# A change to a kernel

A Trainium2 kernel in raw Bass. Each change is traced through the code before it is run; then its result is given, and at the end why.

## The inputs

From the reference program:

~~~python
kernel_name = 'mk_macaron_d4_jaxref_r8_d9d932'
~~~

The reference program's inputs, by name, type and shape:

~~~text
L0_attn_x: float32 [4, 512, 128]
L0_attn_qkv_w: float32 [384, 128]
L0_attn_qkv_b: float32 [384]
L0_attn_proj_w: float32 [128, 128]
L0_attn_proj_b: float32 [128]
L0_attn_rel_pos_emb: float32 [255, 128]
L0_ffn_gate_w: float32 [8, 128]
L0_ffn_w1: float32 [8, 128, 512]
L0_ffn_b1: float32 [8, 512]
L0_ffn_w2: float32 [8, 512, 128]
L0_ffn_b2: float32 [8, 128]
L1_attn_Wq1: float32 [64, 128]
L1_attn_Wk1: float32 [64, 128]
L1_attn_Wq2: float32 [128, 128]
L1_attn_Wk2: float32 [128, 128]
L1_attn_Wv: float32 [128, 128]
L1_attn_Wo: float32 [128, 128]
L1_attn_bo: float32 [128]
L1_ffn_gate_weight: float32 [8, 128]
L1_ffn_w_gate: float32 [8, 64, 128]
L1_ffn_w_up: float32 [8, 64, 128]
L1_ffn_w_down: float32 [8, 128, 64]
L1_ffn_ws_gate: float32 [128, 128]
L1_ffn_ws_up: float32 [128, 128]
L1_ffn_ws_down: float32 [128, 128]
L2_attn_W_in: float32 [128, 256]
L2_attn_b_in: float32 [256]
L2_attn_W_out: float32 [128, 128]
L2_attn_b_out: float32 [128]
L2_ffn_w_gate: float32 [8, 128]
L2_ffn_w_in: float32 [8, 512, 128]
L2_ffn_w_out: float32 [8, 128, 512]
L3_attn_ln_gamma: float32 [128]
L3_attn_ln_beta: float32 [128]
L3_attn_W_qkv: float32 [384, 128]
L3_attn_b_qkv: float32 [384]
L3_attn_W_out: float32 [128, 128]
L3_attn_b_out: float32 [128]
L3_ffn_wg: float32 [128, 8]
L3_ffn_w1: float32 [8, 128, 512]
L3_ffn_b1: float32 [8, 512]
L3_ffn_w2: float32 [8, 512, 128]
L3_ffn_b2: float32 [8, 128]
~~~

## The kernel

This version passes the check below. Parts that the changes do not touch are left out, as marked.

~~~python
from contextlib import ExitStack
import concourse.bass as bass
from concourse import mybir
from concourse.bass import IndirectOffsetOnAxis
F32 = mybir.dt.float32
BF16 = mybir.dt.bfloat16
F16 = mybir.dt.float16
U32 = mybir.dt.uint32
ALU = mybir.AluOpType
ACT = mybir.ActivationFunctionType
AX = mybir.AxisListType.X
P = 128
B, T, D = 4, 512, 128
TOKENS = B * T
TILES = TOKENS // P
GROUP = T // P
E = 8
HID = 512
CH = HID // P
HEADS, HD = 16, 8
# ... lines 21 to 26 left out
def semaphores(g, name):
    def sem(n):
        g.spent.append((name, g.nc.alloc_semaphore(f"{name}_{n}")))
        return g.spent[-1][1]
    return sem
def clear_semaphores(g, kept=()):
# ... lines 33 to 38 stand in the diff
        self.rstd, self.xn = sem("ln_rstd"), sem("ln_rows")
        self.xnt_psum, self.xnt = sem("ln_rows_transposed"), sem("ln_columns")
        self.twice = twice
        self.gate = gate
        if gate is not None:
            self.logits_psum, self.logits = sem("ln_logits_psum"), sem("ln_logits")
        if twice:
            self.inner_var, self.affine = sem("ln_inner_var"), sem("ln_affine")
# ... lines 47 to 67 left out
def ln_rows(g, v, s, b, src=None):
    src = g.x if src is None else src
    v.wait_ge(s.rstd, b + 1)
    for i in range(GROUP * b, GROUP * (b + 1)):
        g.nc.vector.tensor_scalar(g.xn[:, i, 0:D], src[:, i, 0:D], g.moments[:, i, 0:1],
                                  g.rstd[:, i:i + 1], ALU.subtract, ALU.mult).then_inc(s.xn, 1)
class TwofoldNorm:
    def __init__(self, g, sb, s):
        self.g, self.s = g, s
        self.var, self.rstd = sb("ln_var_pair", [P, 2, TILES]), sb("ln_rstd_pair", [P, 2, TILES])
        self.factor, self.shift = sb("ln_factor", [P, TILES]), sb("ln_shift", [P, TILES])
# ... lines 79 to 88 left out
    def roots(self, pool, b):
# ... lines 90 to 92 left out
        g.nc.gpsimd.tensor_tensor(self.rstd[:, :, cols], self.var[:, :, cols],
                                  g.neg_half[:, None, cols].to_broadcast([P, 2, GROUP]), ALU.pow).then_inc(s.rstd, 1)
    def rows(self, v, b):
        g, nc, s, cols = self.g, self.g.nc, self.s, slice(GROUP * b, GROUP * (b + 1))
        v.wait_ge(s.rstd, b + 1)
        for i in range(GROUP * b, GROUP * (b + 1)):
            nc.vector.tensor_scalar(g.xn[:, i, 0:D], g.x[:, i, :], g.moments[:, i, 0:1], self.rstd[:, 1, i:i + 1],
                                    ALU.subtract, ALU.mult).then_inc(s.xn, 1)
# ... lines 101 to 103 left out
    def residual(self, act, b):
        g, s = self.g, self.s
        act.wait_ge(s.xn, GROUP * (b + 1))
# ... lines 107 to 110 left out
def ln_transpose(g, pe, s, b, bank, one_bank=False):
    pe.wait_ge(s.xn, GROUP * (b + 1))
    if one_bank and b >= 1:
        pe.wait_ge(s.xnt if s.gate is None else s.logits, b)
# ... lines 115 to 151 left out
def write_untaken(g, queue, mixtures):
    for n in mixtures:
        rows = g.dispatched[n]
        queue.dma_start(rows.rearrange("(p j) d -> p j d", p=P),
                        g.untaken[:, None, :].to_broadcast([P, rows.shape[0] // P, D + 1])).then_inc(g.untaken_written[n], 16)
def zero_returned(g, queue, half):
    rows = g.returned[half * TOKENS:(half + 1) * TOKENS, :]
    queue.dma_start(rows.rearrange("(p j) d -> p j d", p=P),
                    g.untaken[:, None, 0:D].to_broadcast([P, TILES, D])).then_inc(g.returned_zeroed, 16)
class Lead:
    def __init__(self, g, beside, routing):
        sem = semaphores(g, "setup")
        self.g, self.beside, self.routing = g, beside, routing
        self.loaded = [sem(f"x_loaded{b}") for b in range(B)]
        self.small_loaded, self.made, self.ident_made = sem("small_loaded"), sem("made"), sem("ident_made")
        self.masked, self.numbered = sem("masks"), sem("rows_numbered")
        self.ln = LayerNormSems(sem, gate=g.gates[:, 0, :])
        self.rank_bank = g.bank[4:8]
        self.steps = 0
    def sync(self, sp):
        g = self.g
        for b in range(B):
            sp.dma_start(g.x[:, GROUP * b:GROUP * (b + 1), :],
                         g.a["x"][b * T:(b + 1) * T, :].rearrange("(i p) d -> p i d", p=P)).then_inc(self.loaded[b], 16)
# ... lines 176 to 201 left out
    def scalar(self, act):
        g = self.g
        act.wait_ge(self.masked, 6)
        g.nc.scalar.copy(g.xn[:, :, D], g.token[:, 0:TILES]).then_inc(self.numbered, 1)
# ... lines 206 to 208 left out
    def vector(self, v):
        g, nc, ln, routing = self.g, self.g.nc, self.ln, self.routing
# ... lines 211 to 217 left out
        for b in range(B):
            v.wait_ge(self.loaded[b], 16)
# ... lines 220 to 224 left out
        for b in range(B + 1):
            if b < B:
                v.wait_ge(ln.logits, b + 1)
                routing.choose(v, 0, b)
            if b >= 1:
                routing.place(v, 0, GROUP * (b - 1), GROUP, self.rank_bank[b - 1])
        self.beside.sum_heads(v)
    def after(self, pool, ins):
        self.steps += 1
        ins.then_inc(self.masked, 1)
        pool.wait_ge(self.masked, self.steps)
    def gpsimd(self, pool):
        g, nc, beside = self.g, self.g.nc, self.beside
        after = lambda ins: self.after(pool, ins)
        nc.gpsimd.memset(g.ident[:], 0.0).then_inc(self.ident_made, 1)
        pool.wait_ge(self.ident_made, 1)
        nc.gpsimd.affine_select(out=g.ident[:], in_=g.ident[:], compare_op=ALU.not_equal, fill=1.0,
                                base=0, pattern=[[-1, P]], channel_multiplier=1).then_inc(self.ident_made, 1)
        pool.wait_ge(self.ident_made, 2)
        after(nc.gpsimd.tensor_copy(g.identb[:], g.ident[:]))
        after(nc.gpsimd.tensor_copy(beside.identh[:], g.ident[:]))
        after(nc.gpsimd.memset(g.onesb[:], 1.0))
        after(nc.gpsimd.affine_select(out=g.beforeb[:], in_=g.onesb[:], compare_op=ALU.is_ge, fill=0.0,
                                      base=-1, pattern=[[1, P]], channel_multiplier=-1))
        after(nc.gpsimd.iota(g.token_i[:], pattern=[[P, 2 * TILES]], base=0, channel_multiplier=1))
        after(nc.gpsimd.tensor_copy(g.token[:], g.token_i[:]))
        for b in range(B):
            ln_rstd(g, pool, self.ln, b)
        pool.wait_ge(self.numbered, 1)
        for b in range(B):
            self.routing.scatter(pool, 0, GROUP * b, GROUP, g.xn)
        after(nc.gpsimd.memset(beside.flips[:], 0.0))
        after(nc.gpsimd.memset(g.expert_selector[:], 0.0))
        chunks = g.expert_selector[:].rearrange("p c (h r) -> p c h r", h=2)
        for part in range(PARTS):
            after(nc.gpsimd.affine_select(out=chunks, in_=chunks, compare_op=ALU.not_equal, fill=1.0,
                                          base=-part * E, pattern=[[-2, E // 2], [-1, 2], [0, P // 2]], channel_multiplier=1))
        after(nc.gpsimd.memset(g.mask_kq[:], 0.0))
        after(nc.gpsimd.affine_select(out=g.mask_kq[:], in_=g.mask_kq[:], compare_op=ALU.is_ge, fill=MASKED,
                                      base=0, pattern=[[1, P]], channel_multiplier=-1))
        after(nc.gpsimd.memset(g.mask_qk[:], 0.0))
        after(nc.gpsimd.affine_select(out=g.mask_qk[:], in_=g.mask_qk[:], compare_op=ALU.is_ge, fill=MASKED,
                                      base=0, pattern=[[-1, P]], channel_multiplier=1))
        pool.wait_ge(self.routing.scattered, 16 * TILES)
        for part, unit in enumerate((RelativeBias.UNIT, 1.0)):
            for half in range(2):
                rows = slice(HALF * half, HALF * half + HALF)
                after(nc.gpsimd.affine_select(out=beside.flips[rows, part], in_=beside.flips[rows, part], compare_op=ALU.not_equal,
                                              fill=unit, base=1 - P, pattern=[[HALF, 2], [1, P]], channel_multiplier=1))
# ... lines 274 to 276 left out
def first_max_step(g, step, scores, best, work, onehot, tie):
    v, tiles = g.nc.vector, scores.shape[1]
    wide = [P, tiles, E]
# ... lines 280 to 288 left out
class Routing:
    CHOOSE, PLACE = 5, 7
    def __init__(self, g, ctx, name, n, choices, cap):
        sem = semaphores(g, name)
        sb = lambda n, shape, dt=F32: ctx.enter_context(g.nc.sbuf_tensor(f"{name}_{n}", shape, dt))
        self.g, self.choices, self.cap = g, choices, cap
        self.slots, self.dispatched, self.untaken_written = E * cap, g.dispatched[n], g.untaken_written[n]
        self.step, self.chosen, self.counted, self.taken, self.slots_ready, self.scattered = (sem(n) for n in (
            "routing_step", "chosen", "ranks_counted", "ranks_taken", "slots", "scattered"))
        self.steps = 0
        picks = choices * TILES
        self.best, self.tie = sb("best", [P, choices, TILES]), sb("expert_from_last", [P, choices, TILES])
# ... lines 301 to 306 stand in the diff
        self.steps += 1
        ins.then_inc(self.step, 1)
    def own_last(self, v):
        if self.steps:
            v.wait_ge(self.step, self.steps)
    def choose_step(self, v, step, c, b):
# ... lines 313 to 315 left out
        if step == 0 and c == 1:
            v.wait_ge(self.chosen, self.choices * b + 1)
# ... lines 318 to 329 left out
    def count(self, pe, b, bank):
        g, nc = self.g, self.g.nc
        pe.wait_ge(self.chosen, self.choices * b + 1)
# ... lines 333 to 356 left out
    def place_step(self, v, step, c, first, tiles, bank):
# ... lines 358 to 364 left out
        elif step == 1:
            v.wait_ge(self.chosen, self.choices * ((first + tiles) // GROUP - 1) + c + 1)
# ... lines 367 to 378 left out
        else:
            ops.tensor_scalar(self.scatter_i[:, mine], self.slot[:, mine], OUT_OF_BOUNDS, None, ALU.add
                              ).then_inc(self.slots_ready, 1)
# ... lines 382 to 400 stand in the diff
    sizes = [P] * full + [rest] * (rest > 0)
    nt = len(sizes)
    picks = choices * TILES
    tile_loads = 1 + (rest > 0)
    with ExitStack() as ctx:
        sem = semaphores(g, name)
        sb = lambda n, shape, dt=F32: ctx.enter_context(nc.sbuf_tensor(f"{name}_{n}", shape, dt))
        ln = None if last else LayerNormSems(sem, twice, gate)
        small_loaded = sem("biases_loaded")
        w_loaded = [sem("w_loaded0"), sem("w_loaded1")]
        d_loaded = [sem("slots_loaded0"), sem("slots_loaded1")]
        route, exp_in, exp_out = sem("route"), sem("exp_in"), sem("exp_out")
        dt_psum, dt_ready = sem("slots_transposed"), sem("slot_columns")
# ... lines 414 to 421 stand in the diff
        b2_sb = sb("b2", [P, E, D])
        w1_sb = [sb(f"w1_{i}", [P, HID]) for i in range(2)]
        w2_sb = [sb(f"w2_{i}", [P, CH, D]) for i in range(2)]
        d_sb = [sb(f"slots_{i}", [P, nt, D + 1]) for i in range(2)]
        dt_sb = [sb(f"slot_columns_{i}", [P, cap]) for i in range(2)]
        h_sb = [sb(f"hidden_{i}", [P, CH, cap]) for i in range(2)]
        o_sb = [sb(f"out_{i}", [P, nt, D]) for i in range(2)]
        slot_token = [sb(f"slot_tokens_{i}", [P, nt], U32) for i in range(2)]
# ... lines 430 to 441 left out
        o_bank = g.bank[6:8]
        last_bank = [g.bank[7], g.bank[6], g.bank[0], g.bank[1]]
        block = ctx.enter_context(nc.Block(no_gpsimd_drain=True))
        @block.sync
        def _(sp):
# ... lines 447 to 465 left out
            sp.wait_ge(routing.scattered, 16 * picks)
            for i in range(2):
                load_slots(i, i)
            if lead:
                zero_returned(g, sp, 0)
                prefetch.load(sp)
            for e in range(E - 2):
# ... lines 473 to 476 left out
                load_weights(e + 2, e % 2)
                if beside and e < beside.STEPS:
# ... lines 479 to 484 stand in the diff
                for c in range(choices):
                    at = c * TILES + GROUP * b
                    sp.dma_start(back[:, at:at + GROUP, :],
                                 g.returned[c * TOKENS + b * T:c * TOKENS + (b + 1) * T, :].rearrange("(j p) d -> p j d", p=P)
                                 ).then_inc(returned[b], 16)
            if follow:
                follow.first_operands(sp)
            if last:
                for b in range(B):
                    sp.wait_ge(added, choices * GROUP * (b + 1))
# ... lines 495 to 498 left out
        def _(pe):
# ... lines 500 to 505 left out
            pe.wait_ge(routing.taken, B + choices - 1)
# ... lines 507 to 525 left out
            def last_output(e, i):
                pe.wait_ge(h_ready, CH * (e + 1))
                for t, n in enumerate(sizes):
                    if t == 1:
                        pe.wait_ge(o_ready, e + 2)
                    for c in range(CH):
                        mm = nc.tensor.matmul(last_bank[t][0:n, 0:D],
# ... lines 533 to 538 stand in the diff
                    hidden(2 * k + i, i, k + 1)
                    turn_slots(2 * k + i + 1, 1 - i, k + 1 + i)
                    pe.wait_ge(o_ready, 2 * k + i + 1)
                    output(2 * k + i, i)
            for e in (E - 2, E - 1):
                hidden(e, e % 2, E // 2)
                if e == E - 2:
# ... lines 546 to 560 stand in the diff
        def _(act):
            if lead:
                lead.scalar(act)
            if choices == 2:
                nc.scalar.copy(xn2[:, :, 0:D], g.xn[:, :, 0:D])
                nc.scalar.copy(xn2[:, :, D], g.token[:, TILES:2 * TILES]).then_inc(numbered, 1)
            act.wait_ge(exp_in, 1)
            nc.scalar.activation(expd[:] if choices == 1 else expd[:, :, 0], expd[:] if choices == 1 else expd[:, :, 0],
# ... lines 569 to 573 left out
            def hidden(e, i):
                for c in range(CH):
                    act.wait_ge(h_psum, CH * e + c + 1)
                    nc.scalar.activation(h_sb[i][:, c, :], h_bank[c][:, 0:cap], ACT.Relu,
                                         bias=b1_sb[:, bass.ds(e * CH + c, 1)]).then_inc(h_ready, 1)
# ... lines 579 to 599 left out
        def _(v):
# ... lines 601 to 607 left out
            nc.vector.memset(g.spare[:], 0.0).then_inc(o_ready, 2)
# ... lines 609 to 630 left out
            for e in range(E):
# ... lines 632 to 634 left out
                if e >= 2:
                    v.wait_ge(stored[i], 16 * nt * (nth - 1))
# ... lines 637 to 640 left out
                if e == E - 1:
                    for t, m in enumerate(sizes):
                        v.wait_ge(o_psum, e + t + 1)
                        nc.vector.tensor_tensor(o_sb[i][0:m, t, :], last_bank[t][0:m, 0:D], b2_sb[0:m, e, :],
                                                ALU.add).then_inc(o_ready, 1)
# ... lines 646 to 650 left out
                nc.vector.tensor_tensor(o_sb[i][:, 0:full, :], o_bank[i][:, 0:full * D].rearrange("p (t d) -> p t d", d=D),
                                        b2_sb[:, e:e + 1, :].to_broadcast([P, full, D]), ALU.add).then_inc(o_ready, 1)
            def add_rows(b):
                v.wait_ge(returned[b], 16 * choices)
                for c in range(choices):
                    if c:
                        v.wait_ge(added, (choices * b + c) * GROUP)
# ... lines 658 to 661 left out
            for b in range(B + 1):
                if b < B:
                    add_rows(b)
                    if not last:
                        v.wait_ge(added, choices * GROUP * (b + 1))
# ... lines 667 to 670 left out
                if not last and 0 <= b - 1 < B:
                    if twice:
                        twofold.rows(v, b - 1)
                    else:
                        ln_rows(g, v, ln, b - 1)
        @block.gpsimd
        def _(pool):
# ... lines 678 to 687 stand in the diff
                    pool.wait_ge(o_ready, e + 3 + (t if e == E - 1 else 0))
                    nc.gpsimd.indirect_dma_start(
                        out=g.returned[0:choices * TOKENS, :],
                        out_offset=IndirectOffsetOnAxis(ap=slot_token[e % 2][0:m, t:t + 1], axis=0),
                        in_=o_sb[e % 2][0:m, t, :], in_offset=None,
                        bounds_check=choices * TOKENS - 1, oob_is_err=False).then_inc(stored[e % 2], 16)
                if follow and e < E - 1:
# ... lines 695 to 697 left out
            if not last:
                for b in range(B):
                    if twice:
                        twofold.roots(pool, b)
                    else:
                        ln_rstd(g, pool, ln, b)
                    if follow and b == 1:
# ... lines 705 to 726 stand in the diff
        denom = sb("denom", [P, TILES])
        combine = sb("combine", [P, TILES, E])
        combine_parts = sb("combine_parts", [P, TILES, P], BF16)
# ... lines 730 to 732 left out
        hid = sb("hid", [P, 2, chunks, T])
        xnt_bank, turn_bank = g.bank[0], g.bank[1]
        g_bank, u_bank = g.bank[2:4], g.bank[4:6]
        cb_bank, y_bank = g.bank[6], g.bank[7]
        units = [(b, c) for b in range(B) for c in range(chunks)]
# ... lines 738 to 746 stand in the diff
                write_untaken(g, sp, fill)
# ... lines 748 to 754 stand in the diff
                    pe.wait_ge(summed, b)
                for i in range(GROUP):
                    for c in range(chunks):
                        mm = nc.tensor.matmul(y_bank[:, i * D:(i + 1) * D], hid[:, b % 2, c, i * P:(i + 1) * P],
                                              wd_sb[:, c, :], start=(c == 0), stop=(c == chunks - 1))
                mm.then_inc(y_psum, 1)
            def gate_up(k):
                b, c = units[k]
                columns = xnt[:, b * T:(b + 1) * T]
                if k >= 2:
                    pe.wait_ge(silu_done, k - 1)
                    pe.wait_ge(gated, k - 1)
# ... lines 767 to 801 left out
        def _(act):
# ... lines 803 to 807 left out
            for k, (b, c) in enumerate(units):
                act.wait_ge(g_psum, k + 1)
                if k >= 2:
                    act.wait_ge(gated, k - 1)
# ... lines 812 to 824 left out
        def _(v):
# ... lines 826 to 847 left out
            def add(b):
                v.wait_ge(y_psum, b + 1)
                rows = g.x[:, GROUP * b:GROUP * (b + 1), :].rearrange("p t d -> p (t d)")
                nc.vector.scalar_tensor_tensor(rows, y_bank[:], 0.5, rows, ALU.mult, ALU.add).then_inc(summed, 1)
# ... lines 852 to 881 left out
        def _(pool):
            for b in range(B):
                ln_rstd(g, pool, ln, b)
class ExpertProducts:
    STEPS = 4
    def __init__(self, g, ctx, name, products):
        sem = semaphores(g, name)
        self.g, self.products = g, products
        self.loaded = [sem(f"loaded{i}") for i in range(2)]
        self.product, self.copied = sem("product"), sem("copied")
        self.w_in = ctx.enter_context(g.nc.sbuf_tensor(f"{name}_in", [P, 2, 4 * CH, D], F32))
        self.w_out = ctx.enter_context(g.nc.sbuf_tensor(f"{name}_out", [P, 2, 4 * CH, D], F32))
    def load(self, sp, e):
        a, i, pair = self.g.a, e // 2, slice(2 * CH * (e % 2), 2 * CH * (e % 2 + 1))
        rows = slice(2 * e * HID, 2 * (e + 1) * HID)
        for dst, src in ((self.w_in, a["l2_w_in"]), (self.w_out, a["l2_w_out"])):
            sp.dma_start(dst[:, i, pair, :], src[rows, :].rearrange("(c p) d -> p c d", p=P)).then_inc(self.loaded[i], 16)
    def multiply(self, pe, banks):
        for i in range(2):
            pe.wait_ge(self.loaded[i], 64)
            for e in range(4):
                for c in range(CH):
                    mm = self.g.nc.tensor.matmul(banks[i][:, e * D:(e + 1) * D], self.w_in[:, i, e * CH + c, :],
                                                 self.w_out[:, i, e * CH + c, :], start=(c == 0), stop=(c == CH - 1))
            mm.then_inc(self.product, 1)
    def copy(self, act, banks):
        for i in range(2):
            act.wait_ge(self.product, i + 1)
            self.g.nc.scalar.copy(self.products[:, i, :], banks[i][:]).then_inc(self.copied, 1)
def ffn2(g, name, products, gate=None, prefetch=None):
    nc, a = g.nc, g.a
    with ExitStack() as ctx:
        sem = semaphores(g, name)
        sb = lambda n, shape, dt=F32: ctx.enter_context(nc.sbuf_tensor(f"{name}_{n}", shape, dt))
# ... lines 916 to 945 left out
        def _(sp):
# ... lines 947 to 949 left out
        def _(pe):
            for k, (b, u) in enumerate(units):
# ... lines 952 to 956 left out
                at = k % len(order)
# ... lines 958 to 965 left out
        def _(act):
# ... lines 967 to 987 left out
        def _(v):
# ... lines 989 to 1006 left out
            sums, last = 0, {}
# ... lines 1008 to 1021 left out
            def add_shares(b):
                v.wait_ge(summed, b + 1)
                v.wait_ge(partial, (b + 1) * (sum(len(turn) for turn in by_dve) * GROUP))
                tiles = slice(GROUP * b, GROUP * b + len(by_act))
# ... lines 1026 to 1039 left out
        def _(pool):
# ... lines 1041 to 1047 left out
class RecurrenceWeights:
    def __init__(self, g, ctx):
        sb = lambda n, shape: ctx.enter_context(g.nc.sbuf_tensor(f"rec2_{n}", shape, F32))
        self.g, self.loaded = g, semaphores(g, "rec2")("weights_loaded")
        self.win, self.wout = sb("win", [P, 2 * D]), sb("wout", [P, D])
        self.bin, self.bout = sb("bin", [P, 2]), sb("bout", [P, D])
    def load(self, sp):
        a = self.g.a
        for dst, src in ((self.win, a["l2_win"]), (self.wout, a["l2_wout"]), (self.bin, a["l2_bin"]),
                         (self.bout, a["l2_bout"].partition_broadcast(P))):
            sp.dma_start(dst[:], src).then_inc(self.loaded, 16)
def recurrence2(g, name, weights, gate):
    nc, a = g.nc, g.a
    with ExitStack() as ctx:
        sem = semaphores(g, name)
        sb = lambda n, shape, dt=F32: ctx.enter_context(nc.sbuf_tensor(f"{name}_{n}", shape, dt))
        ln = LayerNormSems(sem, gate=gate)
        proj, sig, step = sem("projected"), sem("sigmoids"), sem("step")
        loaded, win, wout, bin_sb, bout = weights.loaded, weights.win, weights.wout, weights.bin, weights.bout
# ... lines 1067 to 1075 left out
        def _(pe):
# ... lines 1077 to 1105 left out
        def _(act):
# ... lines 1107 to 1122 left out
        def _(v):
# ... lines 1124 to 1128 left out
            def add(b):
                v.wait_ge(y_psum, b + 1)
                rows = g.x[:, GROUP * b:GROUP * (b + 1), :]
# ... lines 1132 to 1157 left out
        def _(pool):
            for b in range(B):
                ln_rstd(g, pool, ln, b)
GROUPS = 4
GH = HEADS // GROUPS
NG = B * GROUPS
RING = 4
# ... lines 1165 to 1168 left out
HALF = 64
# ... lines 1170 to 1178 left out
class RelativeBias:
    L = 3 * P
# ... lines 1181 to 1184 left out
    def __init__(self, g, ctx, name, kq, qk, flips):
        sem = semaphores(g, name)
        sb = lambda n, shape, dt=F32: ctx.enter_context(g.nc.sbuf_tensor(f"{name}_{n}", shape, dt))
        self.g, self.kq, self.qk, self.flips = g, kq, qk, flips
        self.loaded, self.summed, self.less_last, self.split, self.lines_filled = (sem(n) for n in (
            "loaded", "summed", "less_last", "split", "lines_filled"))
        self.turned, self.lined, self.stored, self.tiled = (sem(n) for n in (
            "turned", "lined", "lines_stored", "tiled"))
        self.tables = sb("tables", [P, 3, P])
        self.sums = sb("sums", [P, 3, HEADS])
        self.rest = sb("rest", [P, HEADS])
        self.parts = sb("parts", [P, 3, HEADS], F16)
        self.line = sb("line", [self.ROWS, self.L], F16)
        self.identh = sb("identh", [P, P], F16)
    def load(self, sp):
        a = self.g.a
        for k, src in enumerate((a["l0_rel"], a["l0_rel_back"], a["l0_rel"][P - 1, :].partition_broadcast(P))):
            sp.dma_start(self.tables[:, k, :], src).then_inc(self.loaded, 16)
# ... lines 1203 to 1236 left out
    def load_tiles(self, sp, step):
        half, chunk = divmod(step, 2)
        rows = slice(HALF * half, HALF * half + HALF)
        at = half * self.L + HALF * chunk
# ... lines 1241 to 1249 left out
class AttentionWeights:
    def __init__(self, g, ctx, kind):
        sb = lambda n, shape: ctx.enter_context(g.nc.sbuf_tensor(f"att{kind}_{n}", shape, F32))
        self.g, self.layer, self.projected_apart = g, f"l{kind}", kind != 1
        self.loaded = semaphores(g, f"att{kind}")("weights_loaded")
        self.wo, self.bo = sb("wo", [P, D]), sb("bo", [P, D])
        if self.projected_apart:
            self.wq, self.wk, self.wv = sb("wq", [P, P]), sb("wk", [P, P]), sb("wv", [P, P])
            self.bq, self.bk, self.bv = sb("bq", [P, 1]), sb("bk", [P, 1]), sb("bv", [P, D])
            self.loads = 16 * 8
        else:
            self.wqk = sb("wqk", [P, T])
            self.loads = 16 * 3
    def load(self, sp):
        part = lambda n: self.g.a[f"{self.layer}_{n}"]
        if self.projected_apart:
            pairs = [(self.wq, part("wq")), (self.wk, part("wk")), (self.wv, part("wv")), (self.bq, part("bq")),
                     (self.bk, part("bk")), (self.bv, part("bv").partition_broadcast(P))]
        else:
            pairs = [(self.wqk, part("wqk"))]
        for dst, src in pairs + [(self.wo, part("wo")), (self.bo, part("bo").partition_broadcast(P))]:
            sp.dma_start(dst[:], src).then_inc(self.loaded, 16)
class AttentionStart:
    def __init__(self, g, ctx, name, weights):
        sem = semaphores(g, name)
        sb = lambda n, shape, dt=F32: ctx.enter_context(g.nc.sbuf_tensor(f"{name}_{n}", shape, dt))
        self.g, self.weights, self.scale = g, weights, HD ** -0.5
        self.ones_placed, self.values_zeroed, self.q_scaled = sem("ones_placed"), sem("values_zeroed"), sem("query_bias_scaled")
        self.proj, self.taken, self.hi_ready, self.rem_ready, self.mid_ready, self.parts_ready = (sem(n) for n in (
            "projected", "projections_taken", "high_parts", "remainders", "middle_parts", "parts"))
        self.written, self.first_written = sem("terms_written"), sem("first_terms_written")
        self.op_loaded = [sem(f"operands{i}") for i in range(RING)]
        self.bq_scaled = sb("bq_scaled", [P, 1])
        self.rest, self.parts = sb("qk", [P, 2, T]), sb("parts", [P, 2, PARTS, T], BF16)
        self.q_op = sb("queries", [P, RING, GH // 2, T], BF16)
        self.k_op = sb("keys", [P, RING, GH // 2, T], BF16)
        self.values = sb("values", [P, 2, GROUP, HEADS, VW])
        self.op_loads = 4
    def scale_bias(self, v):
        v.wait_ge(self.weights.loaded, self.weights.loads)
        self.g.nc.vector.tensor_scalar(self.bq_scaled[:], self.weights.bq[:], self.scale, None, ALU.mult
                                       ).then_inc(self.q_scaled, 1)
    def place_ones(self, pool, i):
        for r in range(2):
            self.g.nc.gpsimd.memset(self.k_op[HALF * r + 32:HALF * (r + 1), i, :, :], -1.0).then_inc(self.ones_placed, 1)
# ... lines 1295 to 1306 left out
    def project(self, pe, ln, banks):
        pe.wait_ge(self.weights.loaded, self.weights.loads)
        pe.wait_ge(ln.xnt, 1)
        for w, bank in zip((self.weights.wq, self.weights.wk), banks):
# ... lines 1311 to 1314 left out
        for side, bias, scale in ((0, self.bq_scaled, self.scale), (1, self.weights.bk, 1.0)):
# ... lines 1316 to 1334 left out
    def write_side(self, sp, b, side, rows, done):
        dst = self.g.terms[b % 2][side]
        times = ((0, 0, 3), (3, 1, 2), (5, 2, 1)) if side == 0 else ((0, 0, 3), (3, 0, 2), (5, 0, 1))
        for at, part, n in times:
# ... lines 1339 to 1342 left out
            sp.dma_start(dst[at:at + n, rows, :].rearrange("j r t -> r j t"), src).then_inc(done, 16)
    def load_operands(self, sp, G):
        i, b, q = G % RING, G // GROUPS, G % GROUPS
        for r in range(2):
            for side, op in enumerate((self.q_op, self.k_op)):
                stored = self.g.terms[b % 2][side][:, GROUP_ROWS * q:GROUP_ROWS * (q + 1), :].rearrange(
                    "j (d p r) t -> r j d p t", d=HD, p=GH // 2)
                sp.dma_start(op[HALF * r:HALF * r + MAX_AT, i, :, :], stored[r]).then_inc(self.op_loaded[i], 16)
    def first_operands(self, sp):
        for side in range(2):
            sp.wait_ge(self.parts_ready, side + 1)
            self.write_side(sp, 0, side, slice(0, GROUP_ROWS), self.first_written)
        sp.wait_ge(self.ones_placed, 2)
        sp.wait_ge(self.first_written, 16 * 6)
# ... lines 1357 to 1363 stand in the diff
    scale = HD ** -0.5 if split else KR ** -0.5
    first_query = [P * s if causal else 0 for s in range(GROUP)]
    width = [T - f for f in first_query]
# ... lines 1367 to 1369 left out
    offset, unit_at, at = {}, [], 0
# ... lines 1371 to 1375 left out
    PAIRS = GH // 2
    X = PAIRS * U
    context_at = {1: 0, 2: 1, 4: 2, 5: 3} if causal else {x: x for x in range(X)}
    turn_at = {x: x for x in range(6)} if causal else {0: 0, 1: 1, 2: 2, 3: 3, 4: 4, 6: 5}
    with ExitStack() as ctx:
        sem = semaphores(g, name)
        sb = lambda n, shape, dt=F32: ctx.enter_context(nc.sbuf_tensor(f"{name}_{n}", shape, dt))
        if kind == 0:
            bias_kq, bias_qk, flips = bias
        ln = LayerNormSems(sem, gate=gate)
        loaded, wo, bo = weights.loaded, weights.wo, weights.bo
# ... lines 1387 to 1390 left out
        else:
# ... lines 1392 to 1394 left out
            op_loaded = [sem(f"operands{i}") for i in range(RING)]
# ... lines 1396 to 1399 left out
        cols_psum, probs_ready = sem("columns_pass"), sem("probs")
# ... lines 1401 to 1414 left out
        if split:
            wq, wk, wv, bq, bk, bv = weights.wq, weights.wk, weights.wv, weights.bq, weights.bk, weights.bv
            bq_scaled, q_scaled, rest, parts = begun.bq_scaled, begun.q_scaled, begun.rest, begun.parts
            q_op, k_op = begun.q_op, begun.k_op
            op_loads, max_loads = begun.op_loads, 8
        else:
            wqk = weights.wqk
            pj = sb("pj", [P, 2, GROUP, T])
# ... lines 1423 to 1429 stand in the diff
        rows_bank = lambda k: 2 * (k % 2)
        cols_bank = 4
        o_bank, misc_bank = g.bank[6], g.bank[7]
        block = ctx.enter_context(nc.Block(no_gpsimd_drain=True))
        def make_outer(engine, ops, G, side):
# ... lines 1435 to 1438 left out
            for t in range(GROUP):
# ... lines 1440 to 1443 left out
                wide = [P, R1, R2, GH]
# ... lines 1445 to 1449 left out
        def _(sp):
# ... lines 1451 to 1457 left out
            def write_parts(G):
                if G >= 2:
                    sp.wait_ge(op_loaded[(G - 2) % RING], 16 * op_loads * ((G - 2) // RING + 1))
# ... lines 1461 to 1464 left out
            def load_operands(G):
                i, b, q = G % RING, G // GROUPS, G % GROUPS
                if G >= RING:
                    sp.wait_ge(cols_psum, 2 * X * (G - RING + 1))
                else:
                    sp.wait_ge(ones_placed, (2 if split else 1) * (G + 1))
# ... lines 1471 to 1473 left out
                else:
# ... lines 1475 to 1477 left out
                    sp.dma_start(q_op[0:KR, i, 0, :, :], part(0, 0)).then_inc(op_loaded[i], 16)
                    sp.dma_start(q_op[KR:3 * KR, i, 0, :, :], stored[0][0:2 * KR]).then_inc(op_loaded[i], 16)
                    sp.dma_start(q_op[0:3 * KR, i, 1, :, :], stored[0][0:3 * KR]).then_inc(op_loaded[i], 16)
                    sp.dma_start(k_op[0:KR, i, 0, :, :], part(1, 2)).then_inc(op_loaded[i], 16)
                    sp.dma_start(k_op[KR:3 * KR, i, 0, :, :], stored[1][KR:3 * KR]).then_inc(op_loaded[i], 16)
                    sp.dma_start(k_op[0:3 * KR, i, 1, :, :], stored[1][0:3 * KR]).then_inc(op_loaded[i], 16)
            def load_maxima(G):
                sp.wait_ge(max_turned, G + 1)
                i = G % RING
                for quarter in range(4):
                    queries = lambda rows: rows.rearrange("k p (t a c) -> k p t a c", t=GROUP, a=4)[:, :, :, quarter, :]
                    if split:
                        for r in range(2):
                            at = 32 * quarter + GH * r
                            sp.dma_start(queries(q_op[HALF * r + MAX_AT:HALF * r + K_ROWS, i, :, :]),
                                         max_t[at:at + GH, G % 2, :]).then_inc(max_loaded[G % 2], 16)
                    else:
                        at = 32 * quarter
                        sp.dma_start(queries(q_op[MAX_AT1:K_ROWS1, i, 1, :, :]),
                                     max_t[at:at + MAX_PARTS * GH, G % 2, :]).then_inc(max_loaded[G % 2], 16)
            for n, b, q in slots():
                if (1 if split else 0) <= n + 3 < NG:
                    load_operands(n + 3)
                if 0 <= n + 1 < NG:
                    load_maxima(n + 1)
                if not split and 0 <= n + 4 < NG:
# ... lines 1504 to 1509 stand in the diff
        def _(pe):
            misc_last, other_last = [], []
            def bank_free(last, *reader):
                for s, value in last:
                    pe.wait_ge(s, value)
                last[:] = [reader]
# ... lines 1516 to 1535 left out
            def rows_bias(G, p, u):
                k, c0, pair = G * X + p * U + u, 0, PAIRS * (G % GROUPS) + p
                for t in row_units[u]:
                    w = keys_seen[t]
                    near = min(2 * P, w) if kind == 0 else P
# ... lines 1541 to 1554 left out
            def columns_unit(G, p, u, r):
# ... lines 1556 to 1572 left out
                if kind == 3:
                    mm.then_inc(cols_psum, 1)
            def columns_bias(G, p, u):
                c0, pair = 0, PAIRS * (G % GROUPS) + p
                for s in units[u]:
                    w, last = min(2 * P, width[s]), s == units[u][-1]
                    for n in range(BIAS_PARTS):
                        for chunk in range(2):
                            for r in range(2):
# ... lines 1582 to 1586 left out
                                if end:
                                    mm.then_inc(cols_psum, 1)
                    c0 += width[s]
            def columns_mask(r, u):
# ... lines 1591 to 1595 left out
                mm.then_inc(cols_psum, 1)
            def context_half(G, x):
                s, half = divmod(x, 2)
                if half == 0:
                    pe.wait_ge(probs_ready, 2 * (X * G + U + s + 1))
# ... lines 1601 to 1756 left out
        def _(act):
# ... lines 1758 to 1856 left out
        def _(v):
# ... lines 1858 to 1989 left out
        def _(pool):
# ... lines 1991 to 2019 left out
            def add_bias(b):
                rows = g.x[:, GROUP * b:GROUP * (b + 1), :]
                if b == 0:
                    pool.wait_ge(loaded, weights.loads)
                nc.gpsimd.tensor_tensor(rows, rows, bo[:, None, :].to_broadcast([P, GROUP, D]), ALU.add).then_inc(biased, 1)
            if not split:
                for i in range(RING):
                    nc.gpsimd.memset(k_op[MAX_AT1:P, i, 1, :, :], -1.0).then_inc(ones_placed, 1)
# ... lines 2028 to 2065 left out
class Shared:
    def __init__(self, nc, a, out):
        sb = lambda n, shape, dt=F32: nc.alloc_sbuf_tensor(n, shape, dt)
# ... lines 2069 to 2072 left out
        self.xn = sb("normalised_rows", [P, TILES, D + 1])
# ... lines 2074 to 2087 left out
        self.identb = sb("identb", [P, P], BF16)
# ... lines 2089 to 2096 left out
        self.bank = [self.psum[:, i, :] for i in range(8)]
# ... lines 2098 to 2100 left out
        self.dispatched = [nc.dram_tensor(f"dispatched{n}", (slots, D + 1), F32).ap()
# ... lines 2102 to 2105 left out
def program(nc, a, out, wanted=range(12)):
    g = Shared(nc, a, out)
    gate = [g.gates[:, layer, :] for layer in range(4)]
# ... lines 2109 to 2115 stand in the diff
                weights = AttentionWeights(g, ctx, 0)
                bias_kq = ctx.enter_context(nc.sbuf_tensor("bias_kq", [P, HEADS // 2, 2, BIAS_PARTS, 2 * P], F16))
                bias_qk = ctx.enter_context(nc.sbuf_tensor("bias_qk", [P, HEADS // 2, 2, 2 * P], F16))
                flips = ctx.enter_context(nc.sbuf_tensor("flips", [P, 2, 2, P], F16))
                begun = AttentionStart(g, ctx, "att0", weights)
                with ExitStack() as beside:
                    bias = RelativeBias(g, beside, "bias", bias_kq, bias_qk, flips)
                    mixture("moe0_0", "l0", first, 0, beside=bias, prefetch=weights, follow=begun, lead=Lead(g, bias, first))
# ... lines 2124 to 2136 stand in the diff
            ffn2(g, "ffn2_0", products, prefetch=weights)
            recurrence2(g, "rec2", weights, gate[2])
        ffn2(g, "ffn2_1", products, gate[3])
    clear_semaphores(g)
    with ExitStack() as routes:
        first, second = route(routes, 2, "route3_0", 2, CAP3), route(routes, 3, "route3_1", 2, CAP3)
        with ExitStack() as ctx:
            weights = AttentionWeights(g, ctx, 3)
            begun = AttentionStart(g, ctx, "att3", weights)
# ... lines 2146 to 2163 left out
    for layer, w, bias, wo, bo in (("l0", "L0_attn_qkv_w", "L0_attn_qkv_b", "L0_attn_proj_w", "L0_attn_proj_b"),
                                   ("l3", "L3_attn_W_qkv", "L3_attn_b_qkv", "L3_attn_W_out", "L3_attn_b_out")):
# ... lines 2166 to 2198 left out
~~~

## The check

Each version is built for the chip and then run in the instruction-level simulator with its race detector on. The run must end, and the outputs must be finite and agree with the reference within bounds. A version can fail by a data race, a semaphore race, a deadlock, NaN or inf, wrong values, a read of memory that it has not written, or a refusal by the build. The simulator fills memory that was never written with NaN and refuses most reads of bytes that still belong to an earlier tile.

## Change 1, to the kernel above

~~~diff
--- before.py
+++ after.py
@@ -33,6 +33,9 @@
     g.nc.clear_and_free_semaphores([s for name, s in g.spent if name not in kept])
     g.nc.all_engine_barrier(sem_only=True)
     g.spent[:] = [(name, s) for name, s in g.spent if name in kept]
+def keep_clock(g, pe, bank, times):
+    for _ in range(times):
+        g.nc.tensor.matmul(bank[:], g.identb[:], g.identb[:, None, :].to_broadcast([P, GROUP, P]), start=True, stop=True)
 class LayerNormSems:
     def __init__(self, sem, twice=False, gate=None):
         self.stats, self.moments, self.var_eps = sem("ln_stats"), sem("ln_moments"), sem("ln_var_eps")
@@ -301,6 +304,7 @@
         self.hot = sb("onehot", [P, choices, TILES, E], BF16)
         self.work, self.rest = sb("route_work", [P, GROUP, E]), sb("rest_logits", [P, GROUP, E])
         self.product = sb("rank_products", [P, TILES, E])
+        self.spot = sb("spot", [P, 1])
         self.base, self.rank, self.keep = sb("base", [P, picks]), sb("rank", [P, picks]), sb("keep", [P, picks])
         self.slot, self.scatter_i = sb("slot", [P, picks]), sb("scatter_i", [P, picks], U32)
     def mark(self, ins):
@@ -382,19 +386,21 @@
     def place(self, v, c, first, tiles, bank):
         for step in range(self.PLACE):
             self.place_step(v, step, c, first, tiles, bank)
-    def scatter(self, pool, c, first, tiles, rows):
+    def scatter(self, pool, c, first, tiles, rows, near=None):
         if c == 0 and first == 0:
             pool.wait_ge(self.untaken_written, 16)
         pool.wait_ge(self.slots_ready, (first + tiles) // GROUP + c)
         for k in range(first, first + tiles):
             at = c * TILES + k
+            if near and k == first + tiles - GROUP:
+                self.g.nc.gpsimd.memset(self.spot[:], 0.0).then_inc(near, 1)
             self.g.nc.gpsimd.indirect_dma_start(
                 out=self.dispatched[0:self.slots, :],
                 out_offset=IndirectOffsetOnAxis(ap=self.scatter_i[:, at:at + 1], axis=0),
                 in_=rows[:, k, :], in_offset=None,
                 bounds_check=self.slots - 1, oob_is_err=False).then_inc(self.scattered, 16)
 def moe_capacity(g, name, routing, routed, w1, b1, w2, b2, last=False, twice=False, gate=None, beside=None, prefetch=None,
-                 products=None, follow=None, lead=None):
+                 products=None, follow=None, lead=None, later=None):
     nc = g.nc
     choices, cap, dispatched = routing.choices, routing.cap, routing.dispatched
     full, rest = cap // P, cap % P
@@ -414,8 +420,10 @@
         h_psum, h_ready = sem("hidden_psum"), sem("hidden")
         o_psum, o_ready = sem("out_psum"), sem("out_rows")
         stored = [sem("stored0"), sem("stored1")]
+        near = sem("last_scatters_begun")
         numbered, numbers_ready, added = sem("rows_numbered"), sem("slot_tokens"), sem("added")
         x_stored = sem("x_stored") if last else None
+        later_loaded = sem("next_weights_loaded") if later else None
         returned = [sem(f"rows_returned{b}") for b in range(B)]
         xn2 = sb("second_rows", [P, TILES, D + 1]) if choices == 2 else None
         b1_sb = sb("b1", [P, E * CH])
@@ -479,6 +487,8 @@
                     beside.load_tiles(sp, e)
                 if products and e < products.STEPS:
                     products.load(sp, e)
+            if later:
+                later.load(sp, later_loaded)
             for i in range(2):
                 sp.wait_ge(stored[i], 16 * nt * (E // 2))
             for b in range(B):
@@ -533,6 +543,8 @@
                                               h_sb[i][:, c, t * P:t * P + n], w2_sb[i][:, c, :],
                                               start=(c == 0), stop=(c == CH - 1))
                     mm.then_inc(o_psum, 1)
+            pe.wait_ge(near, 1)
+            keep_clock(g, pe, o_bank[1], 20)
             turn_slots(0, 0, 1)
             with pe.Fori(0, E // 2 - 1) as k:
                 for i in range(2):
@@ -546,15 +558,26 @@
                     turn_slots(E - 1, 1, E // 2)
                 pe.wait_ge(o_ready, e + 1)
                 (output if e == E - 2 else last_output)(e, e % 2)
+            if later:
+                pe.wait_ge(later_loaded, 48)
             if products:
                 pe.wait_ge(dt_ready, E)
                 pe.wait_ge(o_ready, E + 1 + nt)
                 products.multiply(pe, xnt_bank)
             if follow:
+                keep_clock(g, pe, g.bank[2], 54 if choices == 2 else 38)
+            if not last:
+                pe.wait_ge(returned[0], 16 * choices)
+                keep_clock(g, pe, g.bank[2], 14)
+            if follow:
                 ln_transpose(g, pe, ln, 0, g.bank[2])
                 follow.project(pe, ln, o_bank)
                 for b in range(1, B):
+                    if b >= 2:
+                        keep_clock(g, pe, g.bank[2 + b], 8)
                     ln_transpose(g, pe, ln, b, g.bank[2 + b])
+                pe.wait_ge(o_ready, E + 1 + nt)
+                keep_clock(g, pe, last_bank[2], 14)
             elif not last:
                 ln_transpose_and_logits(g, pe, ln, range(B), lambda b: g.bank[2 + b])
         @block.scalar
@@ -678,10 +701,10 @@
             if lead:
                 lead.gpsimd(pool)
             for b in to_route:
-                routing.scatter(pool, 0, GROUP * b, GROUP, g.xn)
+                routing.scatter(pool, 0, GROUP * b, GROUP, g.xn, near if choices == 1 and b == B - 1 else None)
             if choices == 2:
                 pool.wait_ge(numbered, 1)
-                routing.scatter(pool, 1, 0, TILES, xn2)
+                routing.scatter(pool, 1, 0, TILES, xn2, near)
             pool.wait_ge(g.returned_zeroed, 16 * choices)
             for e in range(E):
                 for t, m in enumerate(sizes):
@@ -705,22 +728,31 @@
                         follow.remainders(pool)
                     if follow and b == 2:
                         follow.low(pool)
-def ffn1(g, name, gate=None, prefetch=None, fill=()):
+FFN_CHUNKS = 5
+class GatedWeights:
+    def __init__(self, g, queries):
+        self.g, at = g, FFN_CHUNKS * P
+        room = queries[:, 0, :, :, :].rearrange("p s j t -> p (s j t)").bitcast(F32)
+        self.wg, self.wu = room[:, 0:at], room[:, at:2 * at]
+        self.wd = room[:, 2 * at:3 * at].rearrange("p (c d) -> p c d", d=D)
+    def load(self, sp, loaded):
+        a = self.g.a
+        sp.dma_start(self.wg, a["l1_gate_w"]).then_inc(loaded, 16)
+        sp.dma_start(self.wu, a["l1_up_w"]).then_inc(loaded, 16)
+        sp.dma_start(self.wd, a["l1_down_w"].rearrange("(c p) d -> p c d", p=P)).then_inc(loaded, 16)
+def ffn1(g, name, weights, gate=None, prefetch=None, fill=()):
     nc, a = g.nc, g.a
-    routed, chunks = 4, 5
-    wide = chunks * P
+    routed, chunks = 4, FFN_CHUNKS
     with ExitStack() as ctx:
         sem = semaphores(g, name)
         sb = lambda n, shape, dt=F32: ctx.enter_context(nc.sbuf_tensor(f"{name}_{n}", shape, dt))
         ln = LayerNormSems(sem, gate=gate)
-        loaded = sem("weights_loaded")
         scores_done, route = sem("scores_done"), sem("route")
         weights_ready, turned, columns_ready = sem("combine_ready"), sem("combine_turned"), sem("combine_columns")
         g_psum, u_psum, cb_psum, y_psum = sem("gate_psum"), sem("up_psum"), sem("combine_psum"), sem("y_psum")
         silu_done, gated, hidden, summed = sem("silu_done"), sem("gated"), sem("hidden"), sem("summed")
         xnt = g.xnt
-        wg_sb, wu_sb = sb("wg", [P, wide]), sb("wu", [P, wide])
-        wd_sb = sb("wd", [P, chunks, D])
+        wg_sb, wu_sb, wd_sb = weights.wg, weights.wu, weights.wd
         scores, others, work = (sb(n, [P, TILES, E]) for n in ("scores", "others", "work"))
         best = sb("best", [P, 2, TILES])
         onehot = sb("onehot", [P, 2, TILES, E])
@@ -738,9 +770,6 @@
         block = ctx.enter_context(nc.Block(no_gpsimd_drain=True))
         @block.sync
         def _(sp):
-            sp.dma_start(wg_sb[:], a["l1_gate_w"]).then_inc(loaded, 16)
-            sp.dma_start(wu_sb[:], a["l1_up_w"]).then_inc(loaded, 16)
-            sp.dma_start(wd_sb[:], a["l1_down_w"].rearrange("(c p) d -> p c d", p=P)).then_inc(loaded, 16)
             if prefetch:
                 prefetch.load(sp)
             if fill:
@@ -748,7 +777,6 @@
                 zero_returned(g, sp, 1)
         @block.tensor
         def _(pe):
-            pe.wait_ge(loaded, 48)
             def down(b):
                 pe.wait_ge(hidden, chunks * (b + 1))
                 if b >= 1:
@@ -1357,7 +1385,7 @@
         self.load_operands(sp, 0)
         for side in range(2):
             self.write_side(sp, 0, side, slice(GROUP_ROWS, P), self.written)
-def attention(g, name, kind, weights, gate, bias=None, routing=None, begun=None):
+def attention(g, name, kind, weights, gate, bias=None, routing=None, begun=None, queries=None, later=None):
     nc, a = g.nc, g.a
     causal = kind != 3
     split = kind != 1
@@ -1423,7 +1451,8 @@
             outer = sb("outer", [P, 2, 2, GROUP, P])
             rest = sb("rest", [P, 2, 2, T])
             parts = sb("parts", [P, 2, 2, PARTS, T], BF16)
-            q_op, k_op = sb("queries", [P, RING, 2, GH, T], BF16), sb("keys", [P, RING, 2, GH, T], BF16)
+            q_op, k_op = queries, sb("keys", [P, RING, 2, GH, T], BF16)
+            later_loaded = sem("next_weights_loaded")
             op_loads, max_loads = 6, 4
             outer_ready = [sem("outer_products_q"), sem("outer_products_k")]
             outer_psum, outer_taken = sem("outer_products_turned"), sem("outer_products_taken")
@@ -1504,6 +1533,10 @@
                     write_parts(n + 4)
                 if split and q == 0 and 1 <= b + 1 < B:
                     write_terms(b + 1)
+            if later:
+                sp.wait_ge(cols_psum, 2 * X * (NG - RING + 1))
+                later.load(sp, later_loaded)
+                sp.wait_ge(later_loaded, 48)
             for k in range(2):
                 sp.wait_ge(max_loaded[k], 16 * max_loads * (NG // 2))
         @block.tensor
@@ -2109,7 +2142,10 @@
     route = lambda ctx, n, name, choices, cap: Routing(g, ctx, name, n, choices, cap)
     mixture = lambda name, layer, routing, routed, **more: moe_capacity(
         g, name, routing, routed, a[layer + "_w1"], a[layer + "_b1"], a[layer + "_w2"], a[layer + "_b2"], **more)
-    with nc.sbuf_tensor("products2", [P, 2, 4 * D], F32) as products:
+    with ExitStack() as held:
+        products = held.enter_context(nc.sbuf_tensor("products2", [P, 2, 4 * D], F32))
+        queries1 = held.enter_context(nc.sbuf_tensor("att1_queries", [P, RING, 2, GH, T], BF16))
+        gated = GatedWeights(g, queries1)
         with ExitStack() as routes:
             first, second = route(routes, 0, "route0_0", 1, CAP0), route(routes, 1, "route0_1", 1, CAP0)
             with ExitStack() as ctx:
@@ -2124,13 +2160,14 @@
                 clear_semaphores(g, ("att0", "route0_1"))
                 attention(g, "att0", 0, weights, gate[0], (bias_kq, bias_qk, flips), routing=second, begun=begun)
             with ExitStack() as ctx:
-                mixture("moe0_1", "l0", second, B - 1, gate=gate[1], products=ExpertProducts(g, ctx, "products2", products))
+                mixture("moe0_1", "l0", second, B - 1, gate=gate[1], products=ExpertProducts(g, ctx, "products2", products),
+                        later=gated)
         clear_semaphores(g)
         with ExitStack() as ctx:
             weights = AttentionWeights(g, ctx, 1)
-            ffn1(g, "ffn1_0", prefetch=weights)
-            attention(g, "att1", 1, weights, gate[1])
-        ffn1(g, "ffn1_1", gate[2], fill=(2, 3))
+            ffn1(g, "ffn1_0", gated, prefetch=weights)
+            attention(g, "att1", 1, weights, gate[1], queries=queries1, later=gated)
+        ffn1(g, "ffn1_1", gated, gate[2], fill=(2, 3))
         clear_semaphores(g)
         with ExitStack() as ctx:
             weights = RecurrenceWeights(g, ctx)
~~~

### Trace

1. Hunks in order.
- `keep_clock`: matmuls of `g.identb` against itself, 512 columns, into a given PSUM bank.
- `Routing.spot`: [P, 1], 4 bytes a partition.
- `Routing.scatter`: new argument `near`; a Pool memset of `spot` that increments it. `moe_capacity`: new argument `later`.
- Semaphores `near` ("last_scatters_begun") and `later_loaded`.
- SP: `later.load` after the expert loop.
- PE: `pe.wait_ge(near, 1)` and 20 matmuls into `o_bank[1]`.
- PE tail: waits on `later_loaded`, `returned[0]` and `o_ready`; extra matmuls into banks 2, 4, 5 and 0.
- Pool: `near` passed to two scatter calls.
- `GatedWeights` over ring slot 0 of `queries`; `ffn1` loses its own weights, its `loaded` semaphore, three DMAs and the PE wait.
- `attention` takes `queries` and `later`; its SP reloads the weights.
- `program`: `queries1` allocated at the outer level; `gated` passed on.

2. `keep_clock` operands. `identb` is BF16 [P, P], so the stationary operand is 128 by 128. The moving one is [P, 4, 128], 512 columns, with a step of 0 only in a free dimension. Output: 512 fp32, one 2 KiB bank. The Trainium skill's PSUM page sets one bank as the limit, so the size fits. `start=True, stop=True` makes each a group of its own. `identb` is made in `Lead.gpsimd` by `tensor_copy(g.identb[:], g.ident[:])`, before any scatter on that queue, and `after` waits for it. Operands close as legal.

3. Memset of `spot` in `scatter`. The condition is `near and k == first + tiles - GROUP`. With first=12, tiles=4 it holds at k=12, the first trip; with first=0, tiles=16 it holds at k=12 as well. It fires once per call that is given `near`. The buffer is SBUF, legal for Pool, and has no printed reader. Closed, provided that such a call exists in every mixture.

4. Is there such a call in every mixture? The wait sits in the body of `_(pe)` with no condition:
`pe.wait_ge(near, 1)`
`keep_clock(g, pe, o_bank[1], 20)`
It runs in every `moe_capacity`. `near = sem("last_scatters_begun")` is made anew in each, so a count from one mixture cannot serve another. Passing sites: `near if choices == 1 and b == B - 1 else None` inside `for b in to_route`, and `routing.scatter(pool, 1, 0, TILES, xn2, near)` under `choices == 2`.

5. By mixture. A two-choice mixture reaches the second site and gets its increment. `moe0_1` has routed = B - 1 = 3, and its remaining batch is b=3, the first site. `moe0_0` has one choice and a `lead`, so only the first site could serve it, and only if `to_route` contains 3.

6. What is `to_route` for `moe0_0`? Its definition is left out, and `routed` is 0, so `range(routed, B)` would hold 0 to 3. Test that against printed lines of the passing version. `Lead.gpsimd` already runs `for b in range(B): self.routing.scatter(pool, 0, GROUP * b, GROUP, g.xn)`. That is 4 x 4 = 16 indirect DMAs, each adding 16 to `scattered`, 256 in all, and `pool.wait_ge(self.routing.scattered, 16 * TILES)` waits for exactly 256 inside the lead. SP's `sp.wait_ge(routing.scattered, 16 * picks)` is also 256 and is followed by `load_slots`.

7. If `to_route` also held 0 to 3, Pool would write `dispatched` a second time after 256, while SP reads the same rows with nothing between them. That is a DRAM race, and the version before the change passes the race detector. So `to_route` must be empty where there is a lead. `Lead.vector` agrees: it chooses for every b and places all four groups.

8. Follow `moe0_0`. Lead's scatter call has no sixth argument and the diff does not alter it, so `near` is None there and no `spot` memset is issued. The loop over `to_route` is empty, and `choices == 2` is false. `near` stays 0. PE passes `routing.taken` at B + 1 - 1 = 4, then stops at `near >= 1` before `turn_slots(0, 0, 1)`. ACT then stops at `copy_columns(0, 0)`, Vector at `o_psum`, Pool at `o_ready` 3 before the first return. SP stops no later than at its waits for `stored`, which only Pool's return DMAs raise. No engine can raise `near`: a hang in the first mixture, on every schedule.

9. Remaining places: expert tail. `o_ready` starts at 2, gains 7 for e=0..6 and `nt` for the last expert, so E + 1 + nt is the exact final count. The wait therefore covers reads of `last_bank[2]`, which is bank 0. `returned[0]` gets 16 per choice, so 16 * choices is reached. These counts close.

10. `GatedWeights`. Slot 0 holds 2 x 4 x 512 = 4096 bf16, that is 2048 fp32; the need is 3 x 640 = 1920. The view fits. In `moe0_1` three DMAs give 48, and PE waits for 48 before its block ends, so `ffn1_0` comes after the load. The removed wait goes with the removed loads.

11. Reload in att1. Slot 0 is last used by G=12 of 16. The wait is 2 * X * (16 - 4 + 1) = 2 * X * 13 passes, meaning groups 0 to 12 done, the same bound `load_operands(16)` would need for that slot. `load_maxima(12)` comes earlier in SP order and its transfer feeds passes of G=12. SP then waits for 48 itself, before `ffn1_1`. This closes.

12. Space. `queries1` is 4 x 2 x 4 x 512 x 2 = 32768 bytes a partition, now also held during layer 0's mixtures and attention. Some of the buffers of those scopes are left out, so the total cannot be formed; a refusal by the allocator remains possible but nothing printed shows it.

13. Weighing. The certain fault is the unconditional PE wait on `near` in `moe0_0`, for which the lead's scatters supply no increment. It is met in the first mixture, before any of the new weight sharing is used. The only printed rival is the unsummed growth of 32 KiB. The forecast is a deadlock.

Verdict before the run: it deadlocks (chance of passing: 9 in 100).

### Result

The version deadlocked.

~~~text
DeadlockException: Deadlock detected!
simulate(): machine quiescent with 58 timeline(s) still parked — deadlock:
  core 0 I-1161: parked on SemWait { wait: SyncWait { sync_type: semaphore, id: 180, ant_name: Some("moe0_0_out_rows"), wait_mode: sem_ge_imm, wait_value: Some(3), wait_reg: None }, receive_overhead_ns: 8 }
  core 0 I-261: parked on SemWait { wait: SyncWait { sync_type: semaphore, id: 183, ant_name: Some("moe0_0_last_scatters_begun"), wait_mode: sem_ge_imm, wait_value: Some(1), wait_reg: None }, receive_overhead_ns: 29 }
~~~

## Trying a fix

Step 8 found it: I-261 is the PE parked on moe0_0_last_scatters_begun at 1, which nothing raises. I-1161 waits for moe0_0_out_rows to reach 3, downstream of that. Lead.gpsimd issues this mixture's last scatters, so its b == B - 1 call must carry near.

~~~diff
--- before.py
+++ after.py
@@ -237,5 +237,5 @@
         ins.then_inc(self.masked, 1)
         pool.wait_ge(self.masked, self.steps)
-    def gpsimd(self, pool):
+    def gpsimd(self, pool, near):
         g, nc, beside = self.g, self.g.nc, self.beside
         after = lambda ins: self.after(pool, ins)
@@ -256,5 +256,5 @@
         pool.wait_ge(self.numbered, 1)
         for b in range(B):
-            self.routing.scatter(pool, 0, GROUP * b, GROUP, g.xn)
+            self.routing.scatter(pool, 0, GROUP * b, GROUP, g.xn, near if b == B - 1 else None)
         after(nc.gpsimd.memset(beside.flips[:], 0.0))
         after(nc.gpsimd.memset(g.expert_selector[:], 0.0))
@@ -700,5 +700,5 @@
         def _(pool):
             if lead:
-                lead.gpsimd(pool)
+                lead.gpsimd(pool, near)
             for b in to_route:
                 routing.scatter(pool, 0, GROUP * b, GROUP, g.xn, near if choices == 1 and b == B - 1 else None)
~~~

The lead's call with first = 12 now issues one memset of spot and raises near to exactly 1, after identb is complete and after slots_ready has reached 4. The other mixtures keep their single increment, and no buffer or semaphore is added. The deadlock hid everything later: the PSUM banks that keep_clock overwrites, some of whose readers are left out, and the reload into queries1. Those are the remaining risk, and the printed waits appear to cover them. Chance of passing: 80 in 100.

The patched version passed the check.

The patched version passes, so the added increment closes the hang; it was not run on a chip. The patch cures the fault and gives up nothing of the change: the memset stands before the last four scatters. "must carry near" is too strong: a memset after `lead.gpsimd(pool)` could raise it too, only later. The run shows no fault in the clock matmuls or the reload, but tested no hunk alone.

## Why change 1 failed

The rule that decides the case is that each wait needs enough increments that can be issued without that wait having passed first; it follows from the code and the message. Each `moe_capacity` makes its own `near`, so no other mixture can supply it. Before the change PE had no wait on `near` there. Its printed wait on `routing.taken` is met in `moe0_0`, since the message shows PE past it and parked on `near`. A chip would hang too: the Trainium skill's hang page lists unsatisfiable semaphore waits as a cause.

The trace in hindsight. The forecast was right. Steps 4 to 8 decided it, and they hold.

Recounted: 4 x 4 scatters of 16 give 256, the full count in both waits; the view needs 1920 of 2048 fp32; the queries take 32768 bytes a partition.

The emptiness of `to_route` in steps 6 and 7 was inferred from printed lines, because its definition is left out. The message bears out the part that matters: the wait for 3 is the one Pool reaches after that loop, and `near` was still below 1, so the loop made no call with b = 3. Where step 8 parks SP and Vector rests on left-out lines, and the message prints neither; the hang does not depend on it. Step 12 left the space total open; the build ran and the patched version keeps the allocation, so it fits. The trace named no second fault; the waits and counts of steps 9 to 11 stand unchanged in the patched version.

To carry over. When a semaphore wait is added to a body shared by several calls, list for each call the site that raises that call's own semaphore, including work handed to a helper such as `Lead.gpsimd` whose call the diff left alone.
